# A change to a kernel

A Trainium2 kernel in raw Bass. Each change is traced through the code before it is run; then its result is given, and at the end why.

## The inputs

From the reference program:

~~~python
kernel_name = 'mk_xattn_seq_d2_seqx_r4_90d7a9'
~~~

The reference program's inputs, by name, type and shape:

~~~text
x: float32 [4, 512, 256]
ctx_768: float32 [4, 64, 192]
L0_xattn_ln1_w: float32 [256]
L0_xattn_ln1_b: float32 [256]
L0_xattn_ln2_w: float32 [192]
L0_xattn_ln2_b: float32 [192]
L0_xattn_ln3_w: float32 [256]
L0_xattn_ln3_b: float32 [256]
L0_xattn_Wq: float32 [256, 256]
L0_xattn_Wkv: float32 [192, 512]
L0_xattn_Wproj: float32 [256, 256]
L0_xattn_bproj: float32 [256]
L0_xattn_W1: float32 [256, 1024]
L0_xattn_b1: float32 [1024]
L0_xattn_W2: float32 [1024, 256]
L0_xattn_b2: float32 [256]
L1_xattn_ln1_g: float32 [256]
L1_xattn_ln1_b: float32 [256]
L1_xattn_ln2_g: float32 [256]
L1_xattn_ln2_b: float32 [256]
L1_xattn_ln3_g: float32 [256]
L1_xattn_ln3_b: float32 [256]
L1_xattn_q1_w: float32 [256, 256]
L1_xattn_k1_w: float32 [256, 256]
L1_xattn_v1_w: float32 [256, 256]
L1_xattn_o1_w: float32 [256, 256]
L1_xattn_o1_b: float32 [256]
L1_xattn_q2_w: float32 [256, 256]
L1_xattn_k2_w: float32 [256, 192]
L1_xattn_v2_w: float32 [256, 192]
L1_xattn_o2_w: float32 [256, 256]
L1_xattn_o2_b: float32 [256]
L1_xattn_ff1_w: float32 [2048, 256]
L1_xattn_ff1_b: float32 [2048]
L1_xattn_ff2_w: float32 [256, 1024]
L1_xattn_ff2_b: float32 [256]
~~~

## The kernel

This version passes the check below. Parts that the changes do not touch are left out, as marked.

~~~python
from contextlib import ExitStack
import concourse.bass as bass
from concourse import mybir
F32 = mybir.dt.float32
F32R = mybir.dt.float32r
ACT = mybir.ActivationFunctionType
ALU = mybir.AluOpType
AX = mybir.AxisListType
B, R, D, C, NK = 4, 512, 256, 192, 64
H, HD = 16, 16
T, F = R // 128, D // 128
CK = C // 2
HID = 4 * D
M = HID // 128
EPS = 1e-5
SCALE = float(HD) ** -0.5
LEVELS = 255.0
MAGIC = 1.5 * 2.0 ** 23
VW = 32
VS = HD + 1
VN = H * VS + VW - VS
W0 = {"kv": (2, 2 * D), "q": (2, D), "proj": (2, D), "w1": (2, HID), "w2": (M, D)}
W1 = {"q1": (2, D), "k1": (2, D), "v1": (2, D), "o1": (2, D), "k2": (2, D), "v2": (2, D), "q2": (2, D),
      "o2": (2, D), "ff1": (2, 2 * HID), "ff2": (M, D)}
QN = list(W1)
def offsets(widths):
    at, out = 0, {}
    for name, (tiles, n) in widths.items():
        out[name] = at
        at += tiles * n
    return out, at
# ... lines 32 to 34 left out
VEC = {"a1_g": 2, "a1_b": 2, "a2_g": 2, "a2_b": 2, "a3_g": 2, "a3_b": 2, "b1_g": 2, "b1_b": 2, "b2_g": 2,
       "b2_b": 2, "b3_g": 2, "b3_b": 2, "mlp0_b": M, "ff1_b": 2 * M}
OFFV, NV = {}, 0
# ... lines 38 to 40 left out
ROWS = ["bproj", "b2", "o1_b", "o2_b", "ff2_b"]
BIAS_AFTER = {"a1": "bproj", "a3": "b2", "b1": "o1_b", "b2": "o2_b", "b3": "ff2_b"}
LN_OF = {"xa": "a1", "sa": "b1", "xb": "b2"}
PROJ = {"xa": "proj", "sa": "o1", "xb": "o2"}
COST = {"load": (0, 0, 0, 4), "ctxz": (0, 1.2, 0, 3), "ctx": (0.3, 0.5, 1.4, 2.5), "ctxk": (2.0, 0.4, 0.6, 6.5),
        "ctxr": (0, 0, 0, 0.5), "ln": (0, 2.9, 0, 5.5), "lt": (0.9, 1.2, 2.4, 3.5), "q": (1.7, 1.3, 1.1, 7),
        "k": (1.7, 1.2, 1.0, 1.7), "v": (1.7, 0, 1.1, 3), "qr": (0, 0, 0, 4.5), "kr": (0, 0, 0, 4.5),
        "q:sa": (1.7, 1.3, 1.1, 1.7), "qr:sa:0": (0, 0, 0, 2.2), "kr:sa:0": (0, 0, 0, 0.2),
        "qr:sa:1": (0, 0, 0, 0.2), "qr:xa:0": (0, 0, 0, 1.2), "qr:xb:0": (0, 0, 0, 1.2),
        "max:sa": (0.86, 2.45, 0, 0), "max:x": (1.7, 1.2, 0, 0), "neg": (0.45, 0.6, 0.5, 4.3),
        "neg:sa:0": (0.45, 0.6, 0.5, 0.5), "neg:sa:1": (0.45, 0.6, 0.5, 0.5), "negr:sa:0": (0, 0, 0, 0.1),
        "negr:sa:1": (0, 0, 0, 0.1), "negr": (0, 0, 0, 3), "exp:sa": (0.86, 0, 1.95, 0), "exp:x": (0.43, 0, 0.95, 0),
        "val:sa": (0.94, 0, 0, 0), "val:x": (0.94, 0, 0, 0), "out1": (1.8, 2.1, 0, 3.2), "out2": (0.9, 1.2, 1.0, 2.6),
        "out3": (1.7, 1.3, 0, 2.6), "mlp0": (1.3, 0.6, 1.0, 0), "down0": (1.3, 0, 0, 0), "mlp1": (1.7, 1.2, 1.0, 0),
        "down1": (0.9, 0, 0, 0), "store0": (0, 0, 0, 4), "store1": (0, 0, 0, 4), "stats": (0, 2.2, 0, 3),
        "scalars": (0, 2, 0, 8), "round": (0, 0, 0, 6), "raw": (0, 0, 0, 9), "ones": (0, 0, 0, 2)}
SLACK = 2.0
WARM_FROM, WARM_SHARE, WARM_TIME = 1.0, 0.8, 0.2135
def cost(st):
    name, *rest = st.split(":")
    if st in COST:
        return COST[st]
    if name in ("max", "exp", "val"):
        name += ":sa" if rest[0] == "sa" else ":x"
    return COST[name]
def attention_steps(inst):
    if inst == "sa":
        out = [f"max:sa:{h}" for h in range(8)] + ["neg:sa:0", "max:sa:8", "max:sa:9", "negr:sa:0"]
        out += [f"max:sa:{h}" for h in range(10, H)] + ["neg:sa:1"]
        units = [f"{qd}:{kt}" for qd in range(4) for kt in range(T)]
    else:
        out = [f"max:{inst}:{t}" for t in range(T)] + [f"neg:{inst}:0", f"negr:{inst}:0"]
        units = [f"{qd}:0" for qd in range(4)]
    for i, u in enumerate(units):
        out.append(f"exp:{inst}:{u}")
        if i:
            out.append(f"val:{inst}:{units[i - 1]}")
        if inst == "sa" and i == 2:
            out.append("negr:sa:1")
    return out + [f"val:{inst}:{units[-1]}"]
def thread(par):
    out = []
    turns = [(0, par), (0, par + 2), (1, par), (1, par + 2)]
    for n, (layer, b) in enumerate(turns):
        att = ["xa"] if layer == 0 else ["sa", "xb"]
        steps = [f"load:{layer}"]
        if n == 0:
            steps += ["ctxz", "ctx:xa", "ctxk:xa", "ctxr:xa"]
        for inst in att:
            a = LN_OF[inst]
            steps += [f"ln:{a}", f"lt:{a}"]
            if inst == "sa":
                steps += ["q:sa", "k:sa", "v:sa", "qr:sa:0", "kr:sa:0", "qr:sa:1", "kr:sa:1"]
            else:
                steps += [f"q:{inst}", f"qr:{inst}:0", f"qr:{inst}:1"]
            steps += attention_steps(inst) + [f"out1:{inst}", f"out2:{inst}", f"out3:{inst}"]
        a = "a3" if layer == 0 else "b3"
        steps += [f"ln:{a}", f"lt:{a}"]
        ahead = {}
        if n < 3:
            nl, nb = turns[n + 1]
            x_ = "xa" if nl == 0 else "xb"
            ahead = {0: ("ctxz", nb), 2: (f"ctx:{x_}", nb), 3: (f"ctxk:{x_}", nb), 5: (f"ctxr:{x_}", nb)}
            if nl:
                del ahead[0]
        steps = [(st, b) for st in steps]
        for m in range(M):
            steps.append((f"mlp{layer}:{m}", b))
            if m:
                steps.append((f"down{layer}:{m - 1}", b))
            if m in ahead:
                steps.append(ahead[m])
        steps += [(f"down{layer}:{M - 1}", b), (f"store{layer}", b)]
        out += steps
        if (layer, b) == (0, 3):
            out.insert(out.index(("out3:xa", 3)) + 1, ("ones", 0))
            out.append(("ones", 2))
        if (layer, b) == (0, 1):
            out.insert(out.index(("exp:xa:0:0", 1)), ("ones", 1))
    return out
QSMALL = 8
CHUNKS = [(i, a, min(4 * D, W1[w][0] * W1[w][1] - a)) for i, w in enumerate(QN)
          for a in range(0, W1[w][0] * W1[w][1], 4 * D)]
NCH = len(CHUNKS)
def order():
# ... lines 126 to 132 left out
    def lock(st):
        take, give = [], []
        if st in ("exp:xa:0:0", "exp:sa:0:0", "exp:xb:0:0", "mlp0:0", "mlp1:0"):
            take.append("act")
        if st in ("out1:xa", "out1:sa", "out1:xb", f"down0:{M - 1}", f"down1:{M - 1}"):
            give.append("act")
        return take, give
    at, ready, held, done_, out = [0, 0, 0], [0.0, 6.0, 20.0], {}, set(), []
    pe = dve = act = 0.0
    while any(at[i] < len(threads[i]) for i in range(3)):
        best = None
        for i in range(3):
            if at[i] == len(threads[i]):
                continue
            st = threads[i][at[i]]
            if needs.get(st, st) not in done_ and st in needs:
                continue
            if any(held.get(x_, i) != i for x_ in lock(st[0])[0]):
                continue
            c = cost(st[0])
            start = max(ready[i], pe) if c[0] else ready[i]
            if best is None or start < best[0]:
                best = (start, i, st, c)
        start, i, st, c = best
        at[i] += 1
        if c[0] and start - pe > WARM_FROM:
            out.append((f"warm:{int((start - pe) * WARM_SHARE / WARM_TIME)}", len(out)))
        out.append(st)
        done_.add(st)
        take, give = lock(st[0])
        for x_ in take:
            held[x_] = i
        for x_ in give:
# ... lines 166 to 179 left out
ORDER = order()
def heads(h):
    return h // 8 * 4 + h % 8 // 2, h % 2
def bank_uses():
    plan, count, turn = {}, [0] * 8, {"long": 0, "short": 0}
    def use(key, kind="short"):
        first, n = (0, 2) if kind == "long" else (2, 6)
        k = first + turn[kind] % n
        turn[kind] += 1
        plan[key] = (k, count[k])
        count[k] += 1
    for st, b in ORDER:
        name, *rest = st.split(":")
        if name == "warm":
            k = 2 + turn["short"] % 6
            plan[(st, b)] = (k, count[k])
        elif name == "ctx":
            use((st, b))
        elif name == "ctxk":
            use((st, b, "K"))
            use((st, b, "V"))
        elif name in ("lt", "q", "k", "out2"):
            for f in range(F):
                use((st, b, f))
        elif name in ("v", "out3"):
            for t2 in range(T // 2):
                use((st, b, t2))
        elif name == "max":
            for i in range(T if rest[0] == "sa" else 2):
                use((st, b, i))
        elif name == "neg":
            use((st, b))
        elif name == "exp":
            inst, qd, kt = rest
            if kt == "0":
                use(("pv", inst, b, int(qd)), "long")
            for j in range(4 if inst == "sa" else 2):
                use((st, b, j))
        elif name == "out1":
            for t in range(T):
                use((st, b, t))
        elif name in ("mlp0", "mlp1"):
            if rest[0] == "0":
                for t2 in range(T // 2):
                    use((name, "acc", b, t2), "long")
            if name == "mlp1":
                use((st, b, "g"))
            use((st, b, "h"))
    return plan
def prob_units():
    units, at = {}, 0
    for st, b in ORDER:
        if st.startswith("exp"):
            _, inst, qd, kt = st.split(":")
            n = 4 if inst == "sa" else 2
            units[(st, b)] = (at, n, inst != "sa" or int(kt) == T - 1)
            at += n
    return units
def program(nc, x, ctx_in, w0_in, w1_in, vec_in, rows_in, out):
    plan = bank_uses()
    units = prob_units()
    NP = 8
    tile_unit, quad_used, used = {}, {}, 0
    for u, (first, n, last) in units.items():
# ... lines 244 to 249 left out
    def sb(name, shape, dt, at=None):
        size = 4
        for n in shape[1:]:
            size *= n
        size = (size + 31) // 32 * 32
        if at is None:
            at = top[0]
            top[0] += size
        return nc.alloc_sbuf_tensor_at(name, shape, dt, offset=at), at + size
    def new(name, shape, dt=F32):
        return sb(name, shape, dt)[0]
    xs = [new(f"x{i}", [128, T, D]) for i in range(2)]
# ... lines 262 to 285 left out
    kc_parts = new("kc_parts", [128, 2, 2 * NK], F32R)
    six = [new(f"six{i}", [128, T, 6]) for i in range(2)]
    meanvar = [new(f"meanvar{i}", [128, T, 2]) for i in range(2)]
    vareps = new("vareps", [128, T])
    rstd = [new(f"rstd{i}", [128, T]) for i in range(2)]
    half = new("half", [128, T])
    negmax = [new(f"negmax{i}", [128, T, H]) for i in range(2)]
    rsum = new("rsum", [128, H])
    NQ = len(QN)
# ... lines 295 to 300 left out
    ffb = new("ffb", [128, M])
# ... lines 302 to 306 left out
    hid, at = sb("hid", [128, 2, R], F32, at)
    gate, at = sb("gate", [128, 2, R], F32, at)
# ... lines 309 to 322 left out
    for inst in ("xa", "sa", "xb"):
        for b in range(B):
            scr["q", inst, b] = nc.dram_tensor(f"q_{inst}{b}", (D, 3, R), F32, kind="Internal").ap()
            scr["k", inst, b] = nc.dram_tensor(f"k_{inst}{b}", (D, 3, R if inst == "sa" else NK), F32,
                                               kind="Internal").ap()
            scr["n", inst, b] = nc.dram_tensor(f"n_{inst}{b}", (H, 2, R), F32, kind="Internal").ap()
    mid = nc.dram_tensor("mid", (B, R, D), F32, kind="Internal").ap()
    assert top[0] <= 229376, top[0]
    with ExitStack() as stack:
        psum = stack.enter_context(nc.psum_tensor("banks", [128, 8, 512], F32))
        sems = {}
        def S(name):
            if name not in sems:
                sems[name] = stack.enter_context(nc.semaphore(name.replace(":", "_")))
            return sems[name]
        full = [S(f"bank_full{k}") for k in range(8)]
        free = [S(f"bank_free{k}") for k in range(8)]
        def bank(key):
            return psum[:, plan[key][0], :]
        def claim(pe, key):
            k, before = plan[key]
            if before:
                pe.wait_ge(free[k], before)
            return psum[:, k, :]
        def filled(eng, key):
            k, before = plan[key]
            eng.wait_ge(full[k], before + 1)
            return psum[:, k, :]
        def drained(eng, key):
            k, before = plan[key]
            eng.wait_ge(free[k], before + 1)
        def done(key):
            return full[plan[key][0]]
        def release(key):
            return free[plan[key][0]]
        def nth(b, per, j=0):
            return b * per + j + 1
        def weights(name, kt, a, n, rows_=128):
            if name in W0:
                o = OFF0[name] + kt * W0[name][1] + a
                pair, o = (whl["att"], o) if o < SPLIT0 else (whl["mlp"], o - SPLIT0)
                return tuple(p_[0:rows_, o:o + n] for p_ in pair)
            o = OFF1[name] + kt * W1[name][1] + a
            t_, o = (wn_a, o) if o < SPLIT1 else (wn_b, o - SPLIT1)
            return (t_[0:rows_, o:o + n],)
        def split_to(name, part):
            o, m_ = OFF0[name], W0[name][0] * W0[name][1]
            pair, o = (whl["att"], o) if o < SPLIT0 else (whl["mlp"], o - SPLIT0)
            return pair[part][:, o:o + m_]
        def raw1_of(i):
            o, m_ = OFF1[QN[i]], W1[QN[i]][0] * W1[QN[i]][1]
            if o < SPLIT1:
                return raw1a[:, o:o + m_], wn_a[:, o:o + m_]
            return raw1b[:, o - SPLIT1:o - SPLIT1 + m_], wn_b[:, o - SPLIT1:o - SPLIT1 + m_]
        def passes(xp, wp):
            return [(xp[0], wp[0]), (xp[1], wp[0])] + ([(xp[0], wp[1])] if len(wp) == 2 else [])
        def delta(name, parts=128):
            i = QN.index(name)
            return qs[0:parts, 0, i:i + 1]
        def col(name, i, parts=128):
            o = OFFV[name] + i
            return vec[0:parts, o:o + 1]
        def stack_of(inst, b):
            return k_stack[b % 2] if inst == "sa" else kc_stack[b % 2]
        def index_of(*names):
            found = [s_ for s_ in ORDER if s_[0] in names or s_[0].split(":")[0] in names]
            return found, {s_: i for i, s_ in enumerate(found)}
# ... lines 390 to 392 left out
        mlp_list, mlp_index = index_of("mlp0", "mlp1")
        neg_list, neg_index = index_of("neg")
        out_list, out_index = index_of("out1")
        ln_index = {}
        for inst in ("a1", "a3", "b1", "b2", "b3"):
# ... lines 398 to 411 left out
        def last_use(eng, inst, b):
            filled(eng, ("pv", inst, b, 3))
        def kc_user(b, inst):
            turns = [("xa", b % 2), ("xa", b % 2 + 2), ("xb", b % 2), ("xb", b % 2 + 2)]
            i = turns.index((inst, b))
            return turns[i - 1] if i else None
        def kc_count(inst, b):
            return (0 if inst == "xa" else 2) + b // 2 + 1
        block = stack.enter_context(nc.Block())
        @block.sync
        def _(sp):
            def loaded(dst, src, sem):
                sp.dma_start(dst, src).then_inc(S(sem), 16)
# ... lines 425 to 438 left out
            def send(d, parts_, kind, sem):
                both, one = (0, 2) if kind == "q" else (1, 0)
                sp.dma_start(d[:, both:both + 2], parts_(0, 2)).then_inc(S(sem), 16)
                sp.dma_start(d[:, one:one + 1], parts_(0, 1)).then_inc(S(sem), 16)
            for st, b in ORDER:
# ... lines 444 to 467 left out
                elif name == "ctxr":
                    inst = rest[0]
                    sp.wait_ge(S("kc_sent"), 64 * (ctx_index[(f"ctx:{inst}", b)] + 1))
                    before = kc_user(b, inst)
                    if before:
                        last_use(sp, *before)
                    else:
                        sp.wait_ge(S("kc_set"), 4)
                    src = scr["k", inst, b].rearrange("(hp par d) s n -> par (d s) hp n", par=2, d=HD)
                    for par in range(2):
                        r = 64 * par
                        sp.dma_start(kc_stack[b % 2][r:r + 3 * HD, :, par * NK:par * NK + NK].bitcast(F32),
                                     src[par]).then_inc(S(f"kc_stacked{b % 2}"), 16)
                elif name in ("q", "k"):
                    for m in range(F):
                        drained(sp, (st, b, m))
                        send(scr[name, rest[0], b][m * 128:m * 128 + 128],
                             lambda a, n: qk_parts[:, m, a:a + n, :].bitcast(F32), name, f"qk_sent{m}")
                elif name in ("qr", "kr"):
                    inst, m = rest[0], int(rest[1])
                    sp.wait_ge(S(f"qk_sent{m}"), 32 * (qk_index[(f"{name[0]}:{inst}", b)] + 1))
                    src = scr[name[0], inst, b][m * 128:m * 128 + 128].rearrange(
                        "(hp par d) s n -> par (d s) hp n", par=2, d=HD)
                    if name == "qr":
                        if q_prev[inst, b]:
                            last_use(sp, *q_prev[inst, b])
                        else:
                            sp.wait_ge(S("pool_set"), 4)
                        dst, sem = q_stack[b % 2], f"q_stacked{b % 2}_{m}"
                    else:
                        if b >= 2:
                            last_use(sp, "sa", b - 2)
                        else:
                            sp.wait_ge(S(f"k_ones_set{b}"), 2)
                        dst, sem = k_stack[b % 2], f"k_stacked{b % 2}_{m}"
                    for par in range(2):
                        r = 64 * par
                        sp.dma_start(dst[r:r + 3 * HD, 4 * m:4 * m + 4, :].bitcast(F32), src[par]).then_inc(
                            S(sem), 16)
                elif name == "neg":
                    inst, g = rest[0], int(rest[1])
                    n = 8 if inst == "sa" else 16
                    drained(sp, (st, b))
                    sp.dma_start(scr["n", inst, b][g * 8:g * 8 + n],
                                 neg_parts[0:n, :, :].bitcast(F32)).then_inc(S("neg_sent"), 16)
                elif name == "negr":
                    inst, g = rest[0], int(rest[1])
                    n = 8 if inst == "sa" else 16
                    sp.wait_ge(S("neg_sent"), 16 * (neg_index[(f"neg:{inst}:{g}", b)] + 1))
                    src = scr["n", inst, b][g * 8:g * 8 + n].rearrange("(par hp) q n -> par q hp n", par=2)
                    for par in range(2):
# ... lines 519 to 521 left out
                elif name in ("store0", "store1"):
                    for t2 in range(T // 2):
                        drained(sp, (f"mlp{name[-1]}", "acc", b, t2))
                    sp.dma_start((mid if name == "store0" else out)[b].rearrange("(t p) d -> p t d", p=128),
                                 xs[b % 2][:]).then_inc(S(f"stored{b % 2}"), 16)
            for i in range(2):
                sp.wait_ge(S(f"stored{i}"), 16 * 4)
        @block.gpsimd
        def _(pool):
            nc.gpsimd.memset(ident[:], 0.0).then_inc(S("ident_zero"), 1)
            nc.gpsimd.memset(half[:], -0.5).then_inc(S("ident_zero"), 1)
            pool.wait_ge(S("ident_zero"), 2)
            nc.gpsimd.affine_select(out=ident[:], in_=ident[:], compare_op=ALU.not_equal, fill=1.0, base=0,
                                    pattern=[[-1, 128]], channel_multiplier=1).then_inc(S("ident_ready"), 1)
            for i in range(2):
                nc.gpsimd.memset(vc[i][:], 1.0).then_inc(S("pool_set"), 1)
            nc.gpsimd.memset(vx[0][:], 1.0).then_inc(S("v_ones_set0"), 1)
            for i in range(2):
                nc.gpsimd.memset(q_stack[i][:].bitcast(F32), 0.0).then_inc(S("pool_set"), 1)
            def power(b, ready, n, var, out_, t):
                pool.wait_ge(ready, n)
                nc.gpsimd.tensor_scalar(vareps[:, 0:t], var, EPS, 1.0, ALU.add, ALU.mult).then_inc(S("vareps"), 1)
                power.n += 1
                pool.wait_ge(S("vareps"), power.n)
                return nc.gpsimd.tensor_tensor(out_, vareps[:, 0:t], half[:, 0:t], ALU.pow)
            power.n = 0
            step_n = chunks = 0
            latest = {}
            for st, b in ORDER:
# ... lines 551 to 556 left out
                elif name == "ln":
                    inst = rest[0]
                    i = ln_index[inst, b]
                    power(b, S(f"{inst}_mean"), T * (i + 1), meanvar[b % 2][:, :, 1], rstd[b % 2][:],
                          T).then_inc(S(f"{inst}_rstd"), 1)
                    if i == 0 and inst == "a1":
                        pool.wait_ge(S("rows_loaded"), 16 * len(ROWS))
                    pool.wait_ge(S(f"{inst}_rowz"), T * (i + 1))
                    r = ROWS.index(BIAS_AFTER[inst])
                    for t in range(T):
                        nc.gpsimd.tensor_tensor(xs[b % 2][:, t, :], xs[b % 2][:, t, :], rows[:, r, :],
                                                ALU.add).then_inc(S(f"{inst}_biased"), 1)
                    latest[f"{inst}_biased"] = T * (i + 1)
                elif name == "scalars":
# ... lines 571 to 573 left out
                    nc.gpsimd.partition_all_reduce(allext[:], ext[:], 128,
                                                   bass.bass_isa.ReduceOp.max).then_inc(S("extremes_all"), 1)
                    latest["extremes_all"] = b + 1
                elif name == "round":
                    raw, ints = raw1_of(b)
                    pool.wait_ge(S("quant_scalars"), 1 if b < QSMALL else 2)
                    for a in range(0, raw.shape[1], 2 * R):
                        n = min(2 * R, raw.shape[1] - a)
                        v = raw[:, a:a + n]
                        nc.gpsimd.tensor_scalar(v, v, qs[:, 1, b:b + 1], MAGIC, ALU.mult, ALU.add).then_inc(
                            S("round_step"), 1)
                        pool.wait_ge(S("round_step"), step_n + 1)
# ... lines 586 to 610 left out
            def product(out_, pairs, lhs_is_w):
                for i, (xp, wp) in enumerate(pairs):
                    lhs, rhs = (wp, xp) if lhs_is_w else (xp, wp)
                    last = nc.tensor.matmul(out_, lhs, rhs, start=(i == 0), stop=(i == len(pairs) - 1))
                return last
            def parts(b, kt, a, n):
                return (hiT[b % 2][:, kt, a:a + n], loT[b % 2][:, kt, a:a + n])
            def wait_weights(name):
                if name in W0:
                    pe.wait_ge(S("w0_split"), list(W0).index(name) + 1)
                else:
                    pe.wait_ge(S("integers"), sum(-(-W1[w][0] * W1[w][1] // (2 * R))
                                                  for w in QN[:QN.index(name) + 1]))
# ... lines 624 to 829 left out
        def _(act):
            def split0(i):
                w = list(W0)[i]
                o, m_ = OFF0[w], W0[w][0] * W0[w][1]
                act.wait_ge(S(f"raw0_{w}_loaded"), 16)
                nc.scalar.copy(split_to(w, 0), raw0[:, o:o + m_]).then_inc(S("w0_hi"), 1)
            split0(0)
            act.wait_ge(S("vectors_loaded"), 16)
            for st, b in ORDER:
# ... lines 839 to 930 left out
                elif name == "val":
                    inst, qd, kt = rest[0], int(rest[1]), int(rest[2])
                    if units[(f"exp:{inst}:{qd}:{kt}", b)][2]:
                        o = filled(act, ("pv", inst, b, qd))
                        nc.scalar.copy(o_raw[:, qd, :], o).then_inc(release(("pv", inst, b, qd)), 1)
                elif name == "out2":
                    for f in range(F):
                        o = filled(act, (st, b, f))
                        nc.scalar.copy(hiT[b % 2][:, f, :], o).then_inc(S("o_hiT"), 1)
                elif name in ("mlp0", "mlp1"):
# ... lines 941 to 943 left out
                    if name == "mlp0":
                        o = filled(act, (st, b, "h"))
                        nc.scalar.activation(hid[:, s_, :], o, ACT.Gelu, bias=col("mlp0_b", m)).then_inc(
                            release((st, b, "h")), 1)
                    else:
# ... lines 949 to 951 left out
                        nc.scalar.activation(gate[:, s_, :], o, ACT.Gelu_apprx_tanh,
                                             bias=col("ff1_b", M + m), scale=delta("ff1")).then_inc(
                            release((st, b, "g")), 1)
                    drained(act, (st, b, "h"))
                    nc.scalar.copy(hid_hi[:, s_, :], hid[:, s_, :]).then_inc(S("hid_hi"), 1)
        @block.vector
        def _(dve):
            def split0(i):
                w = list(W0)[i]
                o, m_ = OFF0[w], W0[w][0] * W0[w][1]
                dve.wait_ge(S("w0_hi"), i + 1)
                nc.vector.tensor_tensor(split_to(w, 1), raw0[:, o:o + m_], split_to(w, 0),
                                        ALU.subtract).then_inc(S("w0_split"), 1)
# ... lines 965 to 973 left out
            for st, b in ORDER:
# ... lines 975 to 988 left out
                elif name == "ctxk":
                    dve.wait_ge(S("kc_hi"), ctx_index[(f"ctx:{rest[0]}", b)] + 1)
                    o = filled(dve, (st, b, "K"))
                    nc.vector.tensor_tensor(kc_parts[:, 1, :], o[:, 0:2 * NK], kc_parts[:, 0, :],
                                            ALU.subtract).then_inc(release((st, b, "K")), 1)
                    filled(dve, (st, b, "V"))
                    if (rest[0], b) in (("xa", 0), ("xa", 1)):
                        for i in ((1, 2), (3, 4))[b]:
                            split0(i)
                elif name == "ln":
# ... lines 999 to 1007 left out
                    for t in range(T):
                        nc.vector.bn_stats(six[b % 2][:, t, :], xb[:, t, :]).then_inc(S(f"{inst}_six"), 1)
                    for t in range(T):
                        dve.wait_ge(S(f"{inst}_six"), T * i + t + 1)
                        nc.vector.bn_aggr(meanvar[b % 2][:, t, :], six[b % 2][:, t, :]).then_inc(
                            S(f"{inst}_mean"), 1)
                    dve.wait_ge(S(f"{inst}_rstd"), i + 1)
                    for t in range(T):
                        nc.vector.tensor_scalar(rowz[b % 2][:, t, :], xb[:, t, :], meanvar[b % 2][:, t, 0:1],
                                                rstd[b % 2][:, t:t + 1], ALU.subtract, ALU.mult).then_inc(
                            S(f"{inst}_rowz"), 1)
                elif name == "lt":
                    inst = rest[0]
                    for f in range(F):
                        dve.wait_ge(S(f"{inst}_hiT"), F * ln_index[inst, b] + f + 1)
                        nc.vector.tensor_tensor(loT[b % 2][:, f, :], full_t[b % 2][:, f, :], hiT[b % 2][:, f, :],
                                                ALU.subtract).then_inc(S(f"{inst}_loT"), 1)
                elif name in ("q", "k"):
                    i = qk_index[(st, b)]
                    for m in range(F):
                        dve.wait_ge(S("qk_hi"), F * i + m + 1)
# ... lines 1029 to 1034 left out
                        else:
                            ins = nc.vector.tensor_tensor(qk_parts[:, m, 1, :], o, hi_, ALU.subtract)
                        ins.then_inc(release((st, b, m)), 1)
                elif name == "max":
                    i = int(rest[1])
                    nm = negmax[b % 2]
                    if rest[0] == "sa":
                        hp, par = heads(i)
                        c = hp // 4 * 8 + par * 4 + hp % 4
                        for t in range(T):
                            o = filled(dve, (st, b, t))
                            nc.vector.tensor_reduce(nm[:, t, c:c + 1], o, AX.X, ALU.max, negate=True).then_inc(
                                release((st, b, t)), 1)
                    else:
                        for par in range(2):
                            o = filled(dve, (st, b, par))
                            nc.vector.tensor_reduce(nm[:, i, par * 8:par * 8 + 8],
                                                    o.rearrange("p (h k) -> p h k", k=NK), AX.X, ALU.max,
                                                    negate=True).then_inc(release((st, b, par)), 1)
                elif name == "neg":
                    n = 8 if rest[0] == "sa" else 16
                    dve.wait_ge(S("neg_hi"), neg_index[(st, b)] + 1)
                    o = filled(dve, (st, b))
                    nc.vector.tensor_tensor(neg_parts[0:n, 1, :], o[0:n, :], neg_parts[0:n, 0, :],
                                            ALU.subtract).then_inc(release((st, b)), 1)
                elif name == "out1":
                    for t in range(T):
# ... lines 1062 to 1068 left out
                        nc.vector.tensor_tensor(rowz[b % 2][:, t, :].rearrange("p (h d) -> p h d", d=HD),
                                                o[:, :, 0:HD], rsum[:].unsqueeze(2).broadcast_to([128, H, HD]),
                                                ALU.mult).then_inc(release((st, b, t)), 1)
                elif name == "out2":
                    n = out_index[(st.replace("out2", "out1"), b)]
                    for f in range(F):
                        dve.wait_ge(S("o_hiT"), F * n + f + 1)
# ... lines 1076 to 1078 left out
                elif name == "out3":
                    inst = rest[0]
                    ln = LN_OF[inst]
                    dve.wait_ge(S(f"{ln}_biased"), T * (ln_index[ln, b] + 1))
                    for t2 in range(T // 2):
                        o = filled(dve, (st, b, t2)).rearrange("p (t d) -> p t d", t=2)
# ... lines 1085 to 1087 left out
                        else:
                            ins = nc.vector.scalar_tensor_tensor(out=x2, in0=o, scalar=delta(PROJ[inst]), in1=x2,
                                                                 op0=ALU.mult, op1=ALU.add)
                        ins.then_inc(release((st, b, t2)), 1)
                elif name in ("mlp0", "mlp1"):
                    m = int(rest[0])
                    u = mlp_index[(st, b)]
                    s_ = u % 2
                    if name == "mlp1":
                        o = filled(dve, (st, b, "h"))
                        drained(dve, (st, b, "g"))
                        nc.vector.scalar_tensor_tensor(out=hid[:, s_, :], in0=o, scalar=ffb[:, m:m + 1],
                                                       in1=gate[:, s_, :], op0=ALU.add, op1=ALU.mult).then_inc(
                            release((st, b, "h")), 1)
                    dve.wait_ge(S("hid_hi"), u + 1)
                    nc.vector.tensor_tensor(hid_lo[:, s_, :], hid[:, s_, :], hid_hi[:, s_, :],
                                            ALU.subtract).then_inc(S("hid_lo"), 1)
                elif name in ("down0", "down1") and int(rest[0]) == M - 1:
                    mlp, ln = (("mlp0", "a3"), ("mlp1", "b3"))[int(name[-1])]
                    dve.wait_ge(S(f"{ln}_biased"), T * (ln_index[ln, b] + 1))
                    for t2 in range(T // 2):
                        o = filled(dve, (mlp, "acc", b, t2)).rearrange("p (t d) -> p t d", t=2)
# ... lines 1110 to 1112 left out
                        else:
                            ins = nc.vector.scalar_tensor_tensor(out=x2, in0=o, scalar=prods[:, 2:3], in1=x2,
                                                                 op0=ALU.mult, op1=ALU.add)
                        ins.then_inc(release((mlp, "acc", b, t2)), 1)
                elif name == "stats":
                    i, a, n = CHUNKS[b]
# ... lines 1119 to 1127 left out
                    def step(ins):
                        ins.then_inc(S("scalar_step"), 1)
                        steps[0] += 1
                        dve.wait_ge(S("scalar_step"), steps[0])
# ... lines 1132 to 1169 left out
_VECTORS = {"a1_g": "L0_xattn_ln1_w", "a1_b": "L0_xattn_ln1_b", "a2_g": "L0_xattn_ln2_w", "a2_b": "L0_xattn_ln2_b",
# ... lines 1171 to 1173 left out
def kernel(**inputs):
# ... lines 1175 to 1179 left out
    def pack(weights, widths):
        cols = []
        for name, w in weights.items():
            tiles, n = widths[name]
            rows_ = w.shape[0] // tiles
            tile = _np.zeros((128, tiles, n), w.dtype)
            tile[:rows_] = w.reshape(tiles, rows_, n).transpose(1, 0, 2)
            cols.append(tile.reshape(128, tiles * n))
        return _np.ascontiguousarray(_np.concatenate(cols, axis=1))
# ... lines 1189 to 1200 left out
    args = [nc.dram_tensor(k, v.shape, _mybir.dt.from_np(v.dtype), kind="ExternalInput").ap()
            for k, v in arrays.items()]
    o = nc.dram_tensor("out_0_dram", (B, R, D), _mybir.dt.float32, kind="ExternalOutput").ap()
# ... lines 1204 to 1207 left out
~~~

## The check

Each version is built for the chip and then run in the instruction-level simulator with its race detector on. The run must end, and the outputs must be finite and agree with the reference within bounds. A version can fail by a data race, a semaphore race, a deadlock, NaN or inf, wrong values, a read of memory that it has not written, or a refusal by the build. The simulator fills memory that was never written with NaN and refuses most reads of bytes that still belong to an earlier tile.

## Change 1, to the kernel above

~~~diff
--- before.py
+++ after.py
@@ -43,17 +43,20 @@
 LN_OF = {"xa": "a1", "sa": "b1", "xb": "b2"}
 PROJ = {"xa": "proj", "sa": "o1", "xb": "o2"}
 COST = {"load": (0, 0, 0, 4), "ctxz": (0, 1.2, 0, 3), "ctx": (0.3, 0.5, 1.4, 2.5), "ctxk": (2.0, 0.4, 0.6, 6.5),
-        "ctxr": (0, 0, 0, 0.5), "ln": (0, 2.9, 0, 5.5), "lt": (0.9, 1.2, 2.4, 3.5), "q": (1.7, 1.3, 1.1, 7),
-        "k": (1.7, 1.2, 1.0, 1.7), "v": (1.7, 0, 1.1, 3), "qr": (0, 0, 0, 4.5), "kr": (0, 0, 0, 4.5),
-        "q:sa": (1.7, 1.3, 1.1, 1.7), "qr:sa:0": (0, 0, 0, 2.2), "kr:sa:0": (0, 0, 0, 0.2),
-        "qr:sa:1": (0, 0, 0, 0.2), "qr:xa:0": (0, 0, 0, 1.2), "qr:xb:0": (0, 0, 0, 1.2),
-        "max:sa": (0.86, 2.45, 0, 0), "max:x": (1.7, 1.2, 0, 0), "neg": (0.45, 0.6, 0.5, 4.3),
-        "neg:sa:0": (0.45, 0.6, 0.5, 0.5), "neg:sa:1": (0.45, 0.6, 0.5, 0.5), "negr:sa:0": (0, 0, 0, 0.1),
-        "negr:sa:1": (0, 0, 0, 0.1), "negr": (0, 0, 0, 3), "exp:sa": (0.86, 0, 1.95, 0), "exp:x": (0.43, 0, 0.95, 0),
-        "val:sa": (0.94, 0, 0, 0), "val:x": (0.94, 0, 0, 0), "out1": (1.8, 2.1, 0, 3.2), "out2": (0.9, 1.2, 1.0, 2.6),
-        "out3": (1.7, 1.3, 0, 2.6), "mlp0": (1.3, 0.6, 1.0, 0), "down0": (1.3, 0, 0, 0), "mlp1": (1.7, 1.2, 1.0, 0),
-        "down1": (0.9, 0, 0, 0), "store0": (0, 0, 0, 4), "store1": (0, 0, 0, 4), "stats": (0, 2.2, 0, 3),
-        "scalars": (0, 2, 0, 8), "round": (0, 0, 0, 6), "raw": (0, 0, 0, 9), "ones": (0, 0, 0, 2)}
+        "ctxr": (0, 0, 0, 0.5), "ln": (0, 1.7, 0, 3.1), "lz": (0, 1.3, 0, 1.5), "lt": (0.9, 0, 2.0, 2.3),
+        "ll": (0, 1.2, 0, 1.3), "q": (1.7, 0, 1.0, 1.7), "k": (1.7, 0, 1.0, 1.7), "ql": (0, 1.2, 0, 4.6),
+        "kl": (0, 1.2, 0, 4.6), "v": (1.7, 0, 1.1, 2), "qr": (0, 0, 0, 4.5), "kr": (0, 0, 0, 4.5),
+        "ql:sa": (0, 1.2, 0, 0.1), "qr:sa:0": (0, 0, 0, 0.1), "kr:sa:0": (0, 0, 0, 0.1), "qr:sa:1": (0, 0, 0, 0.1),
+        "qr:xa:0": (0, 0, 0, 1.2), "qr:xb:0": (0, 0, 0, 1.2), "max:sa": (0.86, 2.45, 0, 0),
+        "max:x": (1.7, 1.2, 0, 0), "neg": (0.45, 0, 0.5, 1.4), "nl": (0, 0.6, 0, 3.0), "nl:sa:0": (0, 0.6, 0, 0.1),
+        "nl:sa:1": (0, 0.6, 0, 0.1), "negr:sa:0": (0, 0, 0, 0.1), "negr:sa:1": (0, 0, 0, 0.1), "negr": (0, 0, 0, 3),
+        "neg:sa:0": (0.45, 0, 0.5, 0.5), "neg:sa:1": (0.45, 0, 0.5, 0.5), "exp:sa": (0.86, 0, 1.95, 0),
+        "exp:x": (0.43, 0, 0.95, 0), "val:sa": (0.94, 0, 0, 0), "val:x": (0.94, 0, 0, 0),
+        "out1": (1.8, 2.1, 0, 3.2), "out2": (0.9, 0, 1.0, 1.5), "ol": (0, 1.2, 0, 1.3),
+        "out3": (1.7, 1.3, 0, 2.6), "mlp0": (1.3, 0, 0.55, 0), "low0": (0, 0.6, 0.5, 0), "down0": (1.3, 0, 0, 0),
+        "mlp1": (1.7, 0.65, 0.6, 0), "low1": (0, 0.6, 0.5, 0), "down1": (0.9, 0, 0, 0), "store0": (0, 0, 0, 4),
+        "store1": (0, 0, 0, 4), "stats": (0, 2.2, 0, 3), "scalars": (0, 2, 0, 8), "round": (0, 0, 0, 6),
+        "raw": (0, 0, 0, 9), "ones": (0, 0, 0, 2)}
 SLACK = 2.0
 WARM_FROM, WARM_SHARE, WARM_TIME = 1.0, 0.8, 0.2135
 def cost(st):
@@ -65,18 +68,18 @@
     return COST[name]
 def attention_steps(inst):
     if inst == "sa":
-        out = [f"max:sa:{h}" for h in range(8)] + ["neg:sa:0", "max:sa:8", "max:sa:9", "negr:sa:0"]
-        out += [f"max:sa:{h}" for h in range(10, H)] + ["neg:sa:1"]
+        out = [f"max:sa:{h}" for h in range(8)] + ["neg:sa:0", "max:sa:8", "nl:sa:0", "max:sa:9", "max:sa:10", "negr:sa:0"]
+        out += [f"max:sa:{h}" for h in range(11, H)] + ["neg:sa:1"]
         units = [f"{qd}:{kt}" for qd in range(4) for kt in range(T)]
     else:
-        out = [f"max:{inst}:{t}" for t in range(T)] + [f"neg:{inst}:0", f"negr:{inst}:0"]
+        out = [f"max:{inst}:{t}" for t in range(T)] + [f"neg:{inst}:0", f"nl:{inst}:0", f"negr:{inst}:0"]
         units = [f"{qd}:0" for qd in range(4)]
     for i, u in enumerate(units):
         out.append(f"exp:{inst}:{u}")
         if i:
             out.append(f"val:{inst}:{units[i - 1]}")
-        if inst == "sa" and i == 2:
-            out.append("negr:sa:1")
+        if inst == "sa" and i in (0, 2):
+            out.append("nl:sa:1" if i == 0 else "negr:sa:1")
     return out + [f"val:{inst}:{units[-1]}"]
 def thread(par):
     out = []
@@ -88,14 +91,14 @@
             steps += ["ctxz", "ctx:xa", "ctxk:xa", "ctxr:xa"]
         for inst in att:
             a = LN_OF[inst]
-            steps += [f"ln:{a}", f"lt:{a}"]
+            steps += [f"ln:{a}", f"lz:{a}", f"lt:{a}", f"ll:{a}"]
             if inst == "sa":
-                steps += ["q:sa", "k:sa", "v:sa", "qr:sa:0", "kr:sa:0", "qr:sa:1", "kr:sa:1"]
+                steps += ["q:sa", "ql:sa", "v:sa", "k:sa", "qr:sa:0", "kl:sa", "kr:sa:0", "qr:sa:1", "kr:sa:1"]
             else:
-                steps += [f"q:{inst}", f"qr:{inst}:0", f"qr:{inst}:1"]
-            steps += attention_steps(inst) + [f"out1:{inst}", f"out2:{inst}", f"out3:{inst}"]
+                steps += [f"q:{inst}", f"ql:{inst}", f"qr:{inst}:0", f"qr:{inst}:1"]
+            steps += attention_steps(inst) + [f"out1:{inst}", f"out2:{inst}", f"ol:{inst}", f"out3:{inst}"]
         a = "a3" if layer == 0 else "b3"
-        steps += [f"ln:{a}", f"lt:{a}"]
+        steps += [f"ln:{a}", f"lz:{a}", f"lt:{a}", f"ll:{a}"]
         ahead = {}
         if n < 3:
             nl, nb = turns[n + 1]
@@ -107,10 +110,10 @@
         for m in range(M):
             steps.append((f"mlp{layer}:{m}", b))
             if m:
-                steps.append((f"down{layer}:{m - 1}", b))
+                steps += [(f"low{layer}:{m - 1}", b), (f"down{layer}:{m - 1}", b)]
             if m in ahead:
                 steps.append(ahead[m])
-        steps += [(f"down{layer}:{M - 1}", b), (f"store{layer}", b)]
+        steps += [(f"low{layer}:{M - 1}", b), (f"down{layer}:{M - 1}", b), (f"store{layer}", b)]
         out += steps
         if (layer, b) == (0, 3):
             out.insert(out.index(("out3:xa", 3)) + 1, ("ones", 0))
@@ -286,7 +289,7 @@
     kc_parts = new("kc_parts", [128, 2, 2 * NK], F32R)
     six = [new(f"six{i}", [128, T, 6]) for i in range(2)]
     meanvar = [new(f"meanvar{i}", [128, T, 2]) for i in range(2)]
-    vareps = new("vareps", [128, T])
+    vareps = [new(f"vareps{i}", [128, T]) for i in range(2)]
     rstd = [new(f"rstd{i}", [128, T]) for i in range(2)]
     half = new("half", [128, T])
     negmax = [new(f"negmax{i}", [128, T, H]) for i in range(2)]
@@ -478,7 +481,9 @@
                         r = 64 * par
                         sp.dma_start(kc_stack[b % 2][r:r + 3 * HD, :, par * NK:par * NK + NK].bitcast(F32),
                                      src[par]).then_inc(S(f"kc_stacked{b % 2}"), 16)
-                elif name in ("q", "k"):
+                elif name in ("ql", "kl"):
+                    name = name[0]
+                    st = f"{name}:{rest[0]}"
                     for m in range(F):
                         drained(sp, (st, b, m))
                         send(scr[name, rest[0], b][m * 128:m * 128 + 128],
@@ -504,10 +509,10 @@
                         r = 64 * par
                         sp.dma_start(dst[r:r + 3 * HD, 4 * m:4 * m + 4, :].bitcast(F32), src[par]).then_inc(
                             S(sem), 16)
-                elif name == "neg":
+                elif name == "nl":
                     inst, g = rest[0], int(rest[1])
                     n = 8 if inst == "sa" else 16
-                    drained(sp, (st, b))
+                    drained(sp, (f"neg:{inst}:{g}", b))
                     sp.dma_start(scr["n", inst, b][g * 8:g * 8 + n],
                                  neg_parts[0:n, :, :].bitcast(F32)).then_inc(S("neg_sent"), 16)
                 elif name == "negr":
@@ -540,10 +545,10 @@
                 nc.gpsimd.memset(q_stack[i][:].bitcast(F32), 0.0).then_inc(S("pool_set"), 1)
             def power(b, ready, n, var, out_, t):
                 pool.wait_ge(ready, n)
-                nc.gpsimd.tensor_scalar(vareps[:, 0:t], var, EPS, 1.0, ALU.add, ALU.mult).then_inc(S("vareps"), 1)
+                nc.gpsimd.tensor_scalar(vareps[b % 2][:, 0:t], var, EPS, 1.0, ALU.add, ALU.mult).then_inc(S("vareps"), 1)
                 power.n += 1
                 pool.wait_ge(S("vareps"), power.n)
-                return nc.gpsimd.tensor_tensor(out_, vareps[:, 0:t], half[:, 0:t], ALU.pow)
+                return nc.gpsimd.tensor_tensor(out_, vareps[b % 2][:, 0:t], half[:, 0:t], ALU.pow)
             power.n = 0
             step_n = chunks = 0
             latest = {}
@@ -559,6 +564,9 @@
                     i = ln_index[inst, b]
                     power(b, S(f"{inst}_mean"), T * (i + 1), meanvar[b % 2][:, :, 1], rstd[b % 2][:],
                           T).then_inc(S(f"{inst}_rstd"), 1)
+                elif name == "lz":
+                    inst = rest[0]
+                    i = ln_index[inst, b]
                     if i == 0 and inst == "a1":
                         pool.wait_ge(S("rows_loaded"), 16 * len(ROWS))
                     pool.wait_ge(S(f"{inst}_rowz"), T * (i + 1))
@@ -952,7 +960,10 @@
                         nc.scalar.activation(gate[:, s_, :], o, ACT.Gelu_apprx_tanh,
                                              bias=col("ff1_b", M + m), scale=delta("ff1")).then_inc(
                             release((st, b, "g")), 1)
-                    drained(act, (st, b, "h"))
+                elif name in ("low0", "low1"):
+                    key = (f"mlp{name[-1]}:{rest[0]}", b)
+                    s_ = mlp_index[key] % 2
+                    drained(act, (*key, "h"))
                     nc.scalar.copy(hid_hi[:, s_, :], hid[:, s_, :]).then_inc(S("hid_hi"), 1)
         @block.vector
         def _(dve):
@@ -1011,18 +1022,23 @@
                         dve.wait_ge(S(f"{inst}_six"), T * i + t + 1)
                         nc.vector.bn_aggr(meanvar[b % 2][:, t, :], six[b % 2][:, t, :]).then_inc(
                             S(f"{inst}_mean"), 1)
+                elif name == "lz":
+                    inst = rest[0]
+                    i = ln_index[inst, b]
+                    xb = xs[b % 2]
                     dve.wait_ge(S(f"{inst}_rstd"), i + 1)
                     for t in range(T):
                         nc.vector.tensor_scalar(rowz[b % 2][:, t, :], xb[:, t, :], meanvar[b % 2][:, t, 0:1],
                                                 rstd[b % 2][:, t:t + 1], ALU.subtract, ALU.mult).then_inc(
                             S(f"{inst}_rowz"), 1)
-                elif name == "lt":
+                elif name == "ll":
                     inst = rest[0]
                     for f in range(F):
                         dve.wait_ge(S(f"{inst}_hiT"), F * ln_index[inst, b] + f + 1)
                         nc.vector.tensor_tensor(loT[b % 2][:, f, :], full_t[b % 2][:, f, :], hiT[b % 2][:, f, :],
                                                 ALU.subtract).then_inc(S(f"{inst}_loT"), 1)
-                elif name in ("q", "k"):
+                elif name in ("ql", "kl"):
+                    st = f"{name[0]}:{rest[0]}"
                     i = qk_index[(st, b)]
                     for m in range(F):
                         dve.wait_ge(S("qk_hi"), F * i + m + 1)
@@ -1051,7 +1067,8 @@
                             nc.vector.tensor_reduce(nm[:, i, par * 8:par * 8 + 8],
                                                     o.rearrange("p (h k) -> p h k", k=NK), AX.X, ALU.max,
                                                     negate=True).then_inc(release((st, b, par)), 1)
-                elif name == "neg":
+                elif name == "nl":
+                    st = f"neg:{rest[0]}:{rest[1]}"
                     n = 8 if rest[0] == "sa" else 16
                     dve.wait_ge(S("neg_hi"), neg_index[(st, b)] + 1)
                     o = filled(dve, (st, b))
@@ -1069,7 +1086,8 @@
                         nc.vector.tensor_tensor(rowz[b % 2][:, t, :].rearrange("p (h d) -> p h d", d=HD),
                                                 o[:, :, 0:HD], rsum[:].unsqueeze(2).broadcast_to([128, H, HD]),
                                                 ALU.mult).then_inc(release((st, b, t)), 1)
-                elif name == "out2":
+                elif name == "ol":
+                    st = f"out2:{rest[0]}"
                     n = out_index[(st.replace("out2", "out1"), b)]
                     for f in range(F):
                         dve.wait_ge(S("o_hiT"), F * n + f + 1)
@@ -1089,16 +1107,17 @@
                             ins = nc.vector.scalar_tensor_tensor(out=x2, in0=o, scalar=delta(PROJ[inst]), in1=x2,
                                                                  op0=ALU.mult, op1=ALU.add)
                         ins.then_inc(release((st, b, t2)), 1)
-                elif name in ("mlp0", "mlp1"):
+                elif name == "mlp1":
                     m = int(rest[0])
-                    u = mlp_index[(st, b)]
+                    s_ = mlp_index[(st, b)] % 2
+                    o = filled(dve, (st, b, "h"))
+                    drained(dve, (st, b, "g"))
+                    nc.vector.scalar_tensor_tensor(out=hid[:, s_, :], in0=o, scalar=ffb[:, m:m + 1],
+                                                   in1=gate[:, s_, :], op0=ALU.add, op1=ALU.mult).then_inc(
+                        release((st, b, "h")), 1)
+                elif name in ("low0", "low1"):
+                    u = mlp_index[(f"mlp{name[-1]}:{rest[0]}", b)]
                     s_ = u % 2
-                    if name == "mlp1":
-                        o = filled(dve, (st, b, "h"))
-                        drained(dve, (st, b, "g"))
-                        nc.vector.scalar_tensor_tensor(out=hid[:, s_, :], in0=o, scalar=ffb[:, m:m + 1],
-                                                       in1=gate[:, s_, :], op0=ALU.add, op1=ALU.mult).then_inc(
-                            release((st, b, "h")), 1)
                     dve.wait_ge(S("hid_hi"), u + 1)
                     nc.vector.tensor_tensor(hid_lo[:, s_, :], hid[:, s_, :], hid_hi[:, s_, :],
                                             ALU.subtract).then_inc(S("hid_lo"), 1)
~~~

### Trace

1. Hunks in order.
 - COST: new entries `lz`, `ll`, `ql`, `kl`, `nl`, `ol`, `low0`, `low1`; other costs retuned. Only ORDER is touched.
 - `attention_steps`, `thread`: each step with a subtract tail, `ctx` and `ctxk` apart, is cut in two; for sa, `k` moves behind `v`, and `kl` follows `qr:sa:0`.
 - `vareps` becomes two [128, T] tiles.
 - SP: the sends of `qk_parts` move to `ql`/`kl`, that of `neg_parts` to `nl`.
 - Pool: `power` indexes `vareps[b % 2]`; the bias adds move to `lz`.
 - ACT: the `hid_hi` copy moves to `low0`/`low1`.
 - DVE: `rowz` moves to `lz`, `loT` to `ll` and `ol`, the q/k low part to `ql`/`kl`, the neg low part to `nl`, `hid_lo` to `low*`; the mlp1 product stays in `mlp1`.

2. Do the new names resolve? `cost("ql:xa")` falls to `COST["ql"]`, `cost("nl:xb:0")` to `COST["nl"]`, and `cost("low1:7")` to `COST["low1"]`. `bank_uses` has no branch for the new names, so bank keys stay under `q`, `k`, `neg`, `out2` and `mlp`. DVE `ql` rebuilds `st = "q:sa"`, so `(st, b, m)` is in `plan` and `(st, b)` is in `qk_index`. SP `nl` uses `(f"neg:{inst}:{g}", b)`, also planned. `low0:3` builds `("mlp0:3", b)`, and `(*key, "h")` is `("mlp0:3", b, "h")`, planned. These close. The DVE q/k lines between the `qk_hi` wait and the `else` are left out; if one tests `name`, it now sees `ql`. That is not shown.

3. Is `vareps` safe now that `ln` no longer ends in the rowz wait? Pool can run `ln` for b=0 and then `ln` for b=1 with nothing between. The first pow reads `vareps[0]`, the second tensor_scalar writes `vareps[1]`. The next writer of `vareps[0]` is a later `power` call of the same thread, behind `lz`, whose `pool.wait_ge(S(f"{inst}_rowz"), T * (i + 1))` follows DVE's wait on `{inst}_rstd`, the increment of the pow. The pow has therefore completed. `power.n` counts every tensor_scalar, so the RAW wait on `vareps` keeps its number. The added space is one tile of 32 bytes at most.

4. `ln` to `lz` on DVE: `rowz`, `meanvar`, `rstd` and `xs` are indexed by `b % 2`, and threads 0 and 1 have different parities. The rowz write waits for `{inst}_rstd >= i + 1`; Pool computed that after all T `bn_aggr` increments, so `meanvar` has landed too. The bias add on `xs` still waits for all T rowz increments, which covers the read of `xb`. No order is lost.

5. `lt`/`ll` and `out2`/`ol`: `full_t`, `hiT` and `loT` are per parity. `ll` waits for `{inst}_hiT` at F*i + f + 1: 1 and 2 for i=0, 7 and 8 for i=3. The next product of the same thread comes behind `ll` or `ol`. For `ol`, `st.replace("out2", "out1")` acts on the rebuilt name and gives a key of `out_index`. This holds for first and last batch.

6. The MLP with two slots. ORDER in a turn is mlp:0, mlp:1, low:0, down:0, mlp:2, low:1, down:1, ending low:7, down:7.
 - u=0: slot 0 of `hid` is written; ACT in `low:0` passes `drained(..."h")` and writes `hid_hi[0]`; DVE passes `hid_hi >= 1` and writes `hid_lo[0]`.
 - u=1: `mlp:1` writes `hid[1]` before that, another slot.
 - u=2 in mlp1: DVE overwrites `hid[0]`. ACT's read in `low:0` ended before `hid_hi` reached 1, and DVE has waited for that. DVE's own earlier read ended before `hid_lo` was raised; PE waits for `hid_lo` in `down:0`, ahead of the `mlp:2` product that DVE's write waits for.
 - u=2 in mlp0: ACT overwrites `hid[0]`, which DVE read in `low:0`. ACT waits in `filled` for PE's product; the PE lines that could complete the guard are left out. They had to guard the same slot distance of two before, and `low:0` and `down:0` still stand ahead of `mlp:2`, so a wait on either count can be met.
 - Last trip: `low:7` stands before `down:7`, which gives the act lock back, so the other thread cannot enter its MLP between them. The slot sequence stays whole.

7. mlp1's `hid` RAW: DVE writes `hid`, its increment frees "h", ACT waits `drained` on it, copies, and raises `hid_hi`; DVE waits for that before subtracting. The Trainium skill's VectorE page warns that DRAIN does not make a same-engine read after write safe; here the semaphore chain does. In mlp0 ACT writes `hid` and reads it in `low`, with its own `drained` wait on the activation's increment. Both are ordered.

8. `qk_parts` and `neg_parts` are single buffers shared by both threads. Could the other thread's `q` fall between `q` and `ql`? Its ACT write must wait for `qk_sent`, now sent at `ql`. The ACT lines are left out. Within a thread `ql:sa` precedes `k:sa`, and `kl:sa` precedes its `kr` steps, so the counts `32 * (qk_index + 1)` are met in order. Across threads, q costs 1.7 with PE 1.7, so `ql` becomes eligible about when the PE is free; usually no more than one foreign step slips in.

9. Can a bank freed late block DVE before it gets to the free? q holds 2 of the 6 short banks until `ql`. One foreign sa `max` takes the other 4, which still fits. `neg:sa:0` holds 1, `max:sa:8` takes 4, then comes `nl:sa:0`: 5 of 6, also fitting without foreign steps.

10. `neg:sa:1` is the tight spot. Its bank and `neg_parts` are released at `nl:sa:1`, which follows `exp:sa:0:0`. That exp takes 4 more banks, 5 of 6, and DVE has nothing to do in it. But `exp:sa:0:0` takes the "act" lock. If the other thread holds it long, its steps would claim neg's bank and DVE could stand at its mlp1 or out1 before `nl:sa:1`, a cycle.

11. Does ORDER do that? Rough costs: the lock's exclusive MLP phases, near 20 us, push the threads apart before layer 1. An sa max phase takes about 16 * 2.45 = 39 us and the sa exp phase about 16 * 1.95 = 31 us. With an offset of some 25 to 45 us, the second thread reaches `neg:sa:1` about when the first has passed `out1:sa` and is in its xb prelude, lock free. The ready-time lines of `order` are left out, so this is an estimate. It does not show a collision, nor exclude one.

12. Weighing. No printed line gives a certain fault; data dependences, counts and keys hold. The riskiest access is the neg bank and `neg_parts` held over the lock before `exp:sa:0:0`; what closes it is the step order, supported only by the estimate in step 11. A deadlock there is the main alternative; a race on the shared parts comes behind it. The forecast is a pass, with clear doubt.

Verdict before the run: it passes the check (chance of passing: 60 in 100).

### Result

The version deadlocked.

~~~text
DeadlockException: Deadlock detected!
simulate(): machine quiescent with 42 timeline(s) still parked — deadlock:
  core 0 I-10294: parked on SemWait { wait: SyncWait { sync_type: semaphore, id: 105, ant_name: Some("bank_full5"), wait_mode: sem_ge_imm, wait_value: Some(67), wait_reg: None }, receive_overhead_ns: 7 }
  core 0 I-390: parked on SemWait { wait: SyncWait { sync_type: semaphore, id: 113, ant_name: Some("bank_free5"), wait_mode: sem_ge_imm, wait_value: Some(66), wait_reg: None }, receive_overhead_ns: 0 }
  core 0 I-4060: parked on SemWait { wait: SyncWait { sync_type: semaphore, id: 113, ant_name: Some("bank_free5"), wait_mode: sem_ge_imm, wait_value: Some(66), wait_reg: None }, receive_overhead_ns: 29 }
[cut]
~~~

## Trying a fix

The printed part, which is cut, has two waits for `bank_free5` >= 66 and one for `bank_full5` >= 67. So use 66 of bank 5 is never freed, and the claim of use 67 and its reader stand. The engines are not named; likely they are SP in `drained`, PE in `claim` and DVE in `filled`. SP drains short banks only at `ql`, `kl` and `nl`. Steps 9 and 10 have the mechanism, and step 11 wrongly lets it go. The change moved the frees behind steps that `order` may interleave: `q` holds two of six banks, so two foreign sa `max` steps need 2 + 8. `k`, `neg` and, likely, `out2` are alike. A repair can keep foreign claims out until the tail. `neg:sa:1` must own "act" first, since `exp:sa:0:0` stands before its tail.

~~~diff
--- before.py
+++ after.py
@@ -136,5 +136,10 @@
     def lock(st):
         take, give = [], []
-        if st in ("exp:xa:0:0", "exp:sa:0:0", "exp:xb:0:0", "mlp0:0", "mlp1:0"):
+        name = st.split(":")[0]
+        if name in ("q", "k", "neg", "out2"):
+            take.append("bank")
+        if name in ("ql", "kl", "nl", "ol"):
+            give.append("bank")
+        if st in ("exp:xa:0:0", "neg:sa:1", "exp:xb:0:0", "mlp0:0", "mlp1:0"):
             take.append("act")
         if st in ("out1:xa", "out1:sa", "out1:xb", f"down0:{M - 1}", f"down1:{M - 1}"):
@@ -154,4 +159,6 @@
                 continue
             c = cost(st[0])
+            if c[0] and held.get("bank", i) != i:
+                continue
             start = max(ready[i], pe) if c[0] else ready[i]
             if best is None or start < best[0]:
~~~

Between a holding step and its tail only the same thread may claim banks: at most `neg` plus four, five of six. Foreign writes of `qk_parts` and `neg_parts` cannot enter a pair either. Taking "act" at `neg:sa:1` keeps `exp:sa:0:0` from waiting inside a pair. The risks are the left-out handling of `give` and `needs`, an empty choice in `order`, and a race that the deadlock hid. The waits and counts are rebuilt from `ORDER`, so a pass is likelier. Chance of passing: 76 in 100.

The patched version failed with a data race.

~~~text
RaceCondition: Serialization hazard (Pool instruction with Q7 core 2 writing SBUF partitions 32-47 then Pool instruction with Q7 core 0 writing SBUF partitions 32-47): the earlier instruction is Pool instruction #37 and engine Pool is only synchronized with Pool instructions through #36 when the current instruction issues; two Q7 cores both reading, or both writing, the same 16 SBUF partitions at the same time can corrupt data and hang the Pool engine (seen on trn2 hardware). Make the Pool engine wait for the earlier instruction's completion before it issues the current one.
Earlier instruction:
I-619 :  PL TensorTensor wait:S[vareps]>=5 out=[dt.float32@rstd0_88_set:[[4, 128], [1, 4]]] in=[dt.float32@vareps0_86_set:[[4, 128], [1, 4]], dt.float32@half_90_set:[[4, 128], [1, 4]]] op=AluOpType.pow  update:S[a3_rstd]++1
Current instruction:
[cut]
~~~

### A second try, on top of the first

The deadlock is gone, and a race that it hid now shows. I-619 is a `pow` of `power` that raises `a3_rstd`. Pool is synchronized only through #36, not through it (#37), when an instruction follows whose core 0 writes partitions 32-47, which core 2 wrote in the `pow`. The current instruction is cut. Cores count from the start partition, so it starts at 32, likely a `ones` write. Before the change, `ln` itself went on to the `rowz` wait, which follows the `pow`, and the adds were entered in `latest`. Change 1 moved both into `lz`, so a step can fall between, while `latest` has no entry for the `pow`. Left-out lines likely wait for all of `latest`. The repair enters `{inst}_rstd` there at i + 1, as each `ln` raises it once.

~~~diff
--- before.py
+++ after.py
@@ -572,4 +572,5 @@
                     power(b, S(f"{inst}_mean"), T * (i + 1), meanvar[b % 2][:, :, 1], rstd[b % 2][:],
                           T).then_inc(S(f"{inst}_rstd"), 1)
+                    latest[f"{inst}_rstd"] = i + 1
                 elif name == "lz":
                     inst = rest[0]
~~~

A narrow Pool write that waits for `latest` then also waits for the last `pow` of each name. That count is met by Pool's own earlier instruction, so it adds no cycle, and an old count stays met. The `tensor_scalar` of `power` is already waited for. The risk is that the left-out code does not wait on every entry of `latest`, or that another race shows later. The keys have the form of the `_biased` ones, so a pass is likelier. Chance of passing: 82 in 100.

The patched version passed the check.

The run confirms both patches together; the second was not tried alone, and the patched version was not run on a chip. They cure both faults. The "bank" lock adds more order than needed: it also bars foreign steps that would fit in free banks, and gives up that overlap. "SP drains short banks only at `ql`, `kl` and `nl`" holds only of printed lines: SP's lines 444 to 467 are left out. The `latest` patch guessed at left-out waits. The second try calls the race one that the deadlock hid; but the first patch also changed `ORDER`, which may be what brought the race out.

## Why change 1 failed

`bank_uses` hands out six short banks in rotation, and `claim` makes PE wait until the bank's previous use is released. Engine streams run in order, so the step that frees a bank must stand in `ORDER` before any step in which the freeing engine waits for the bank's next use, or for PE work behind that claim. Before the change, DVE's release stood in the same step as the claim.

Take `neg:sa:0` at place p. `max:sa:8` takes p+1 to p+4, and a foreign `max` before `nl:sa:0` takes p+5 and then p. This instance is only likely.

A chip would hang too; the Trainium skill's page on debugging hangs lists unsatisfiable waits as a cause.

The second rule is Pool's. The Trainium skill's GPSIMD page says that consecutive Pool instructions are no barrier between Q7 cores. Cores count from the operand's start partition, so a write that starts at partition 32 gives partitions 32-47 to another core than a full-height write does, and needs a wait that covers the earlier one, or an explicit drain, between them. The `rowz` wait inside `ln` gave that order before the change.

The trace in hindsight. Step 9 went wrong. It counted "5 of 6, also fitting without foreign steps", yet the scheduler may place foreign steps there. With `neg:sa:0` and `max:sa:8` in place, one foreign `max` of 2 or 4 banks makes 7 or 9 of 6. Its q count allows for one foreign step, and step 8 supported that with "usually no more than one foreign step slips in", which nothing checked. The printed candidate tests in `order` look at `needs` and at the lock, never at banks. That showed the missing guard before the run.

Step 10 described the right kind of cycle, but tied it to the act lock and `neg:sa:1`. Step 11 then set it aside on rough times, although no lock is needed around `neg:sa:0` or `q`. Step 12's "what closes it is the step order" was therefore no closure.

Steps 3 and 4 missed the second fault. Step 3 asked only whether the next writer of `vareps[0]` comes after the `pow`, and step 4 ended with "No order is lost". Neither asked which Pool instruction with another start partition could now stand between `ln` and `lz`. The race on `qk_parts` and `neg_parts` that step 12 ranked second appeared in no run.

To carry over. When a consumer's release moves to a later step of a static multi-engine order, while banks are claimed in rotation at the earlier step, count the banks of every step that the scheduler may place between them, other threads' included. If the rotation can wrap, and the releasing engine would wait on the wrapped bank or on work behind its claim before it reaches the release, look for the printed test that forbids it. When a wait moves to a later step too, ask what else it ordered, Pool instructions on other start partitions included.
